# A change to a kernel

A Trainium2 kernel in raw Bass. Each change is traced through the code before it is run; then its result is given, and at the end why.

## The inputs

From the reference program:

~~~python
kernel_name = 'mk_conv_seq_d2_conv_nchw192_914bc8'
~~~

The reference program's inputs, by name, type and shape:

~~~text
x: float32 [8, 192, 64, 64]
L0_conv_ln_w: float32 [192]
L0_conv_ln_b: float32 [192]
L0_conv_in_proj_w: float32 [384, 192]
L0_conv_conv_w: float32 [192, 1, 3, 3]
L0_conv_conv_b: float32 [192]
L0_conv_x_proj_w: float32 [4, 20, 192]
L0_conv_dt_proj_w: float32 [4, 192, 12]
L0_conv_dt_proj_b: float32 [4, 192]
L0_conv_A_log: float32 [4, 192, 4]
L0_conv_Ds: float32 [4, 192]
L0_conv_out_norm_w: float32 [192]
L0_conv_out_norm_b: float32 [192]
L0_conv_out_proj_w: float32 [192, 192]
L1_conv_g_w: float32 [96, 192]
L1_conv_g_b: float32 [96]
L1_conv_theta_w: float32 [96, 192]
L1_conv_theta_b: float32 [96]
L1_conv_phi_w: float32 [96, 192]
L1_conv_phi_b: float32 [96]
L1_conv_W_w: float32 [192, 96]
L1_conv_W_b: float32 [192]
~~~

## The kernel

This version passes the check below. Parts that the changes do not touch are left out, as marked.

~~~python
from contextlib import ExitStack
import numpy as np
import concourse.bass as bass
from concourse import mybir
F32 = mybir.dt.float32
F32R = mybir.dt.float32r
ALU = mybir.AluOpType
ACT = mybir.ActivationFunctionType
AX = mybir.AxisListType
B, C, HH, WW = 8, 192, 64, 64
L = HH * WW
P = 128
R = C - P
NS, RANK, K = 4, 12, 4
O = 96
T = 512
NCH = L // T
RPC = T // WW
# ... lines 19 to 21 left out
LO = 32
ORDER = (0, 2, 1, 3)
EV = 2 * NCH
# ... lines 25 to 28 left out
MT = L // P
MP = MT // 2
NU = 4 * NCH
# ... lines 32 to 34 left out
def build(nc, nb, x, vec, w_in, w_x, w_dt, sel, fold, ident, w_out, w_att, gb, w_w, out):
# ... lines 36 to 38 left out
    with ctx:
        def sb(name, shape, dt=F32, where=ctx):
            return where.enter_context(nc.sbuf_tensor(name, shape, dt))
# ... lines 42 to 49 left out
        aty = ExitStack()
        pf = sb("pf", [P, 2, 2, T], where=aty)
        ph = sb("ph", [P, 2, 2, T], F32R, where=aty)
        pl = sb("pl", [P, 2, 2, T], F32R, where=aty)
        nmx = sb("nmx", [P, 4], where=aty)
        rcol = sb("rcol", [P, 4], where=aty)
        rbt = sb("rbt", [P, 4, O], where=aty)
# ... lines 57 to 63 stand in the diff
        ux = ExitStack()
# ... lines 65 to 72 stand in the diff
        dsum = sb("dsum", [P, 2])
        eps = sb("eps", [P, 1])
# ... lines 75 to 99 left out
        vx = ExitStack()
        gth = sb("gth", [P, MT, O + 1], F32R, where=vx)
        gtl = sb("gtl", [P, MT, O + 1], F32R, where=vx)
        yt = sb("yt", [P, 2, T], where=vx)
        sqb = sb("sqb", [P, T], where=vx)
# ... lines 105 to 111 stand in the diff
        fa = sb("fa", [P, 2, T], where=vx)
        lnx = ExitStack()
        da = sb("da", [P, T], where=lnx)
        db = sb("db", [R, T], where=lnx)
        sqa = sb("sqa", [P, T], where=lnx)
        lnv = sb("lnv", [P, T], where=lnx)
# ... lines 118 to 127 stand in the diff
        xhl = [sb(f"xhl{i}", [P, T], F32R, where=scx) for i in range(2)]
        za = sb("za", [P, 2, T], where=scx)
# ... lines 130 to 139 left out
        ps = ctx.enter_context(nc.psum_tensor("ps", [P, 8, T], F32))
        rden = nc.dram_tensor("rden", [T], F32, kind="Internal").ap()
        ct = nc.dram_tensor("ct", [4 * NS, L], F32, kind="Internal").ap()
        rows = [nc.dram_tensor(f"rows{i}", [NS, T], F32, kind="Internal").ap() for i in range(2)]
# ... lines 144 to 147 left out
        def barrier(eng, b, n):
            eng.sem_inc(mark, 1)
            eng.drain().then_inc(stage_done, 1)
# ... lines 151 to 157 stand in the diff
            "xdbl_ready", "xd_ready", "xhi_ready", "xlo_ready", "xs_ready", "c_stored0", "c_stored1", "c_loaded0", "c_loaded1", "dtpre_ready", "soft_ready", "res_ready", "sp_ready",
            "dt_ready", "du_ready", "dA_ready", "rows_saved", "b_loaded0", "b_loaded1", "cbc_ready", "dbu_ready", "scan_link",
            "hc_ready", "summed", "y0_added", "y1_added", "zero_h",
# ... lines 161 to 167 stand in the diff
                 (wo1[0:R, R:C], w_out[P:C, 0:P]), (wo1[0:R, 0:R], w_out[P:C, P:C]),
                 (wa0[:, :], w_att[0:P]), (wa1[0:R, :], w_att[P:C]), (wa1[R:R + 1, 2 * O:3 * O], gb), (ww[:, :], w_w), (wdt[0:NX + 1, :].rearrange("p (k n) -> p k n", n=2 * P)[:, 0::2, :], w_dt.rearrange("p (k n) -> p k n", n=2 * P)[:, 0::2, :])]
        wk = w_x.rearrange("p (k n) -> p k n", n=64)
        for w, rows_ in ((wx0, slice(0, P)), (wx1, slice(P, 2 * P))):
            for s, k in enumerate((0, 2)):
# ... lines 173 to 178 left out
        for i, kk in enumerate((1, 3)):
# ... lines 180 to 182 left out
        for row in (RANK + NS, R + RANK + NS):
            LOADS.append((gate[row:row + NS, 0, 0:NT * P], c_sel))
        for dst, src in ((slice(0, P), slice(0, P)), (slice(P, P + R), slice(3 * P, 3 * P + R)), (slice(P + R, 2 * P), slice(P, P + R)),
                         (slice(2 * P, 3 * P), slice(2 * P, 3 * P))):
# ... lines 187 to 196 left out
        def run_project(eng, step, early=None):
# ... lines 198 to 217 left out
        def run_attend(eng, attend):
            attend(0, 0, False, True)
            with eng.Fori(0, (NCH - 2) // 2) as cc:
# ... lines 221 to 231 stand in the diff
            for dst, src in LOADS:
                sp.dma_start(dst, src).then_inc(s_load, 16)
            sp.wait_ge(s_load, NL)
            barrier(sp, 0, -1)
            def load(im, i, c, q):
                sp.wait_ge(S["x_free"], i + 1)
                sl = bass.ds(c * T, T)
                sp.dma_start(xa[:, q, :], xr[im, 0:P, sl]).then_inc(S[f"x_loaded{q}"], 16)
                sp.dma_start(xb[0:R, q, :], xr[im, P:C, sl]).then_inc(S[f"x_loaded{q}"], 16)
            for q in range(2):
                load(0, q, q, q)
            with sp.Fori(0, nb) as b:
# ... lines 244 to 250 left out
                def body(at, par, g, before, now, nxt, after):
                    k, c = now
                    if at < EV:
                        sp.wait_ge(S["xd_ready"], b * EV + (at + 1))
                        src = xd[RANK:RANK + NS, :]
                    else:
# ... lines 257 to 259 left out
                        src = xsf[m:m + NS, bass.ds(c * T, T)]
# ... lines 261 to 273 left out
                    if at >= EV:
# ... lines 275 to 278 left out
                        for m, row in ((0, RANK + NS), (2 * NS, R + RANK + NS)):
                            m += NS * (k // 2)
                            src = ct[m:m + NS, :].rearrange("r (h w) -> r h w", w=WW)[:, :, c * RPC:(c + 1) * RPC]
                            dst = xhl[par][row:row + NS, :].bitcast(F32).rearrange("p (h w) -> p h w", w=RPC)
                            sp.dma_start(dst, src).then_inc(S[f"c_loaded{par}"], 16)
# ... lines 284 to 290 left out
                def store(c):
                    sp.wait_ge(S["fin_ready"], (b * NCH + c) * 2 + 4)
                    sl = bass.ds(c * T, T)
                    sp.dma_start(outr[b, 0:P, sl], fa[:, 0, :]).then_inc(S["out_stored"], 16)
                    sp.dma_start(outr[b, P:C, sl], fa[0:R, 1, :]).then_inc(S["out_stored"], 16)
                def attend(c, par, before, nxt):
                    i = b * NCH + c
                    d = b * (NCH - 1) + c
                    if before:
                        sp.wait_ge(S["yraw_ready"], i + 1)
                        sp.dma_start(dcol[:, :], yraw[O:O + 1, :].rearrange("o (p j) -> o p j", j=4)).then_inc(S["den_loaded"], 16)
# ... lines 302 to 314 stand in the diff
            for q in range(2):
                sp.wait_ge(S[f"x_loaded{q}"], nb * (32 * NCH) + 32)
        @block.tensor
        def _(pe):
# ... lines 319 to 321 left out
            mm(ps[0:1, 0, 0:3 * P], vecs[0:R, V_LNB + 1:V_LNB + 2], win1[0:R, :], start=False, stop=True).then_inc(S["bias_row"], 1)
            barrier(pe, 0, -1)
            def mean_of(bank, a, r, s):
                mm(ps[:, bank, :], avg[:, :], a, start=True, stop=False)
                mm(ps[:, bank, :], avg[:, :], r, start=False, stop=True).then_inc(S[s], 1)
            def first_mean(q, im):
                pe.wait_ge(S[f"x_loaded{q}"], im * (32 * NCH) + 32)
                pe.wait_ge(S["xb_zero"], im + 1)
# ... lines 330 to 338 left out
            with pe.Fori(0, nb) as b:
# ... lines 340 to 343 left out
                def remainder(c):
# ... lines 345 to 348 left out
                    for j in range(6):
                        src = padi[1][:, bass.ds(c * RPC + j // 2, RPC), 2 * (j % 2):2 * (j % 2) + WW]
                        m = mm(flat(ps[:, 5, :]), tapw[:, j, :], src, start=(j == 0), stop=(j == 5))
                    m.then_inc(S["rem_ready"], 1)
                def step(c, par, which):
# ... lines 354 to 369 left out
                    if "c" in which:
                        last = isinstance(c, int) and c > NCH
# ... lines 372 to 379 left out
                def dtproj(k, c, at, g):
# ... lines 381 to 386 left out
                    src = xd[:, :] if at < EV else xsf[0:R, c * T:(c + 1) * T]
# ... lines 388 to 390 left out
                def spread(q, k, c, at, g):
# ... lines 392 to 396 left out
                    for e in range(2):
                        j = 2 * q + e
                        src = flat(xhl[at % 2][:, :]) if at < EV else xhl[at % 2][:, :].rearrange("p (h w) -> p w h", w=RPC)
# ... lines 400 to 472 left out
                def early(n):
# ... lines 474 to 491 left out
                i_0 = b * NCH
# ... lines 493 to 511 stand in the diff
                    n = (b * 2 + 1) * NCH + (c + 1)
                    q = 1 - par
                    if "n" in which:
                        mm(ps[:, 0, :], avg[:, :], pad0[:, bass.ds((c + 1) * T, T)], start=True, stop=False)
                        pe.wait_ge(S["yt_ready"], j + 1)
                        if isinstance(c, int) and c < 0:
                            pe.wait_ge(S["rows_zero"], b * 4 + 6)
                            pe.wait_ge(S["row_one"], b + 2)
# ... lines 520 to 529 left out
                    early = "p" in which and not (isinstance(c, int) and c == 0)
# ... lines 531 to 533 left out
                    if "p" in which:
# ... lines 535 to 542 left out
                        for t in range(T // P):
                            dst = ps[:, 5, t * P:t * P + O]
# ... lines 545 to 551 left out
                def theta(c, i, before):
                    if before:
                        pe.wait_ge(S["fin_ready"], i * 2 - 2)
                    theta_of(pad0[:, bass.ds(c * T, T)], pad1[0:R, bass.ds(c * T, T)])
                def shift(i):
                    pe.wait_ge(S["nmx_ready"], i + 1)
# ... lines 558 to 591 stand in the diff
                        q = mm(ps[:, 7, t:t + 1], yraw[O:O + 1, t * P:(t + 1) * P], eye[O:O + 1, O:O + 1],
                               start=True, stop=True)
                    q.then_inc(S["den_ready"], 1)
                def spread_den(i):
                    pe.wait_ge(S["rden_ready"], i + 1)
# ... lines 597 to 599 left out
                def output(i, part, bank=7):
                    if part == 0:
                        pe.wait_ge(S["yn_ready"], i + 2)
                    elif bank == 7:
                        pe.wait_ge(S["fin_ready"], i * 2 + 3)
                    lo, hi = ((0, P), (P, C))[part]
                    mm(ps[0:hi - lo, bank, :], ww[:, lo:hi], yn[:, :], start=True, stop=True).then_inc(S["wy_ready"], 1)
                i_0 = b * NCH
# ... lines 608 to 644 stand in the diff
                first_mean(1, b + 1)
                output(last, 0)
                output(last, 1, 6)
        @block.scalar
        def _(act):
            A = act.activation
# ... lines 651 to 653 left out
            act.wait_ge(S["consts_set"], 1)
            A(negA[:, :], negA[:, :], ACT.Exp).then_inc(S["consts_set"], 1)
            act.wait_ge(S["bias_row"], 1)
            A(win1[R:R + 1, :], ps[0:1, 0, 0:3 * P], ACT.Copy)
            barrier(act, 0, -1)
            def squares(n):
                act.wait_ge(S["dev_ready"], n * 2 + 2)
                A(sqa[:, :], da[:, :], ACT.Square).then_inc(S["sq_ready"], 1)
                A(sqb[0:R, :], db[:, :], ACT.Square).then_inc(S["sq_ready"], 1)
# ... lines 663 to 669 left out
            with act.Fori(0, nb) as b:
# ... lines 671 to 779 left out
                def early(n):
# ... lines 781 to 807 left out
                def split_theta(i, par):
                    act.wait_ge(S["theta_ready"], i + 1)
# ... lines 810 to 816 stand in the diff
                    if "n" in which:
                        squares(n)
                        deviation(n)
                    if "p" in which:
                        act.wait_ge(S["x1_ready"], i * 2 + 2)
# ... lines 822 to 846 stand in the diff
                    for mp in range(MP):
                        s = i * MP + mp
                        if mp == LAG and before:
                            read_sum(i - 1)
                        act.wait_ge(S["st_ready"], s + 1)
                        act.wait_ge(S["pl_ready"], s + 1)
                        A(pf[:, mp % 2, :, :], ps[:, 2 * (mp % 2):2 * (mp % 2) + 2, :], ACT.Exp)\
                            .then_inc(S["pf_ready"], 1)
                        if mp == 0 and nxt:
                            split_theta(i + 1, 1 - par)
# ... lines 857 to 863 stand in the diff
                squares((b + 1) * (2 * NCH))
                deviation((b + 1) * (2 * NCH))
        @block.gpsimd
        def _(pool):
            for t in (win1[:, :], wo1[:, :], wa1[:, :], wx0[:, :], wx1[:, :], wdt[:, :], foldw[:, :], skip1[:, :], eye1[:, :], selr[:, :].bitcast(F32), gate[:, 0, 0:NT * P]):
                pool.memset(t, 0.0).then_inc(S["pads_set"], 1)
# ... lines 870 to 872 left out
            pool.memset(xb[:, :, :], 0.0).then_inc(S["xb_zero"], 1)
            barrier(pool, 0, -1)
            def zero_rows(n, one, tiles):
                for t in tiles:
                    pool.memset(t, 0.0).then_inc(S["rows_zero"], 1)
                pool.wait_ge(S["rows_zero"], n)
                pool.sem_inc(mark, 1)
                pool.memset(nb_[R:R + 1, :], 1.0).then_inc(S["row_one"], 1)
                pool.wait_ge(S["row_one"], one)
                pool.sem_inc(mark, 1)
            zero_rows(2, 1, (sqb[R:P, :], nb_[R:P, :]))
            with pool.Fori(0, nb) as b:
# ... lines 885 to 940 left out
                def set_row(n, t, v):
# ... lines 942 to 953 stand in the diff
        def _(dve):
            TT, TS, STT = dve.tensor_tensor, dve.tensor_scalar, dve.scalar_tensor_tensor
            dve.wait_ge(s_load, NL)
            TS(negA[:, :], vecs[:, V_A:V_A + K * NT], ALOG_MAX, None, ALU.min).then_inc(S["consts_set"], 1)
            for r in range(2):
                dve.tensor_reduce(dsum[:, r:r + 1], vecs[:, V_DS + 4 * r:V_DS + 4 * r + 4], AX.X, ALU.add)\
                    .then_inc(S["dsum_set"], 1)
            dve.wait_ge(S["dsum_set"], 2)
            TS(skip0[:, :], eye[:, :], dsum[:, 0:1], None, ALU.mult)
            TS(skip1[R:P, :], eye[R:P, :], dsum[R:P, 1:2], None, ALU.mult)
            TS(eye1[R:P, :], eye[R:P, :], 1.0, None, ALU.mult)
            dve.wait_ge(S["consts_set"], 2)
            TS(negA[:, :], negA[:, :], -1.0, None, ALU.mult)
            dve.wait_ge(S["bias_row"], 1)
            TS(win0[:, :], win0[:, :], vecs[:, V_LNW:V_LNW + 1], None, ALU.mult)
            TS(win1[0:R, :], win1[0:R, :], vecs[0:R, V_LNW + 1:V_LNW + 2], None, ALU.mult)
# ... lines 970 to 976 stand in the diff
            def link(ins, name, n):
                ins.then_inc(S[name], 1)
                dve.wait_ge(S[name], n)
            def deviate(n, srca, srcb):
                dve.wait_ge(S["mean_ready"], n + 1)
                TT(da[:, :], srca, ps[:, 0, :], ALU.subtract).then_inc(S["dev_ready"], 1)
                TT(db[:, :], srcb, ps[0:R, 0, :], ALU.subtract).then_inc(S["dev_ready"], 1)
# ... lines 984 to 988 left out
            def first_norm(im):
                dve.wait_ge(S["rstd_ready"], im * (4 * NCH) + 2)
                TT(na[:, :], da[:, :], rstd[:, :], ALU.mult).then_inc(S["norm_ready"], 1)
                TT(nb_[0:R, :], db[:, :], rstd[0:R, :], ALU.mult).then_inc(S["norm_ready"], 1)
            first_deviate(0)
            first_norm(0)
            with dve.Fori(0, nb) as b:
                def convolve(c):
                    w = b * NCH + c
                    acc = chunk(u[:, 0], c, 0)
                    for n in range(8):
                        t = n if n < 4 else n + 1
                        dy, dx = t // 3, t % 3
                        src = padi[0][:, bass.ds(c * RPC + dy, RPC), dx:dx + WW]
# ... lines 1003 to 1006 left out
                def step(c, par, which):
# ... lines 1008 to 1033 left out
                    if "u" in which:
                        w = b * NCH + (c - 3)
                        dve.wait_ge(S["cs_ready"], w * 3 + 3)
                        sl = bass.ds((c - 3) * T, T)
# ... lines 1038 to 1040 left out
                dve.sem_inc(S["scan_set"], 1)
# ... lines 1042 to 1087 left out
                def early(n):
# ... lines 1089 to 1103 left out
                i_0 = b * NCH
                dve.memset(mx[:, :, 0:1], -3.0e38).then_inc(S["mx_link"], 1)
# ... lines 1106 to 1115 stand in the diff
                def step(c, par, which):
                    i, j = b * NCH + c, b * NCH + (c + 1)
                    n = (b * 2 + 1) * NCH + (c + 1)
                    if "n" in which:
                        dve.wait_ge(S["gated_ready"], j * 2 + 2)
                        deviate(n, pad0[:, bass.ds((c + 1) * T, T)], yt[0:R, 1 - par, :])
                        if not isinstance(c, int) or c + 2 < NCH:
                            add_rem(c + 2, par)
                    if "p" in which:
# ... lines 1125 to 1127 left out
                        TT(na[:, :], ps[:, 2, :], xa[:, par, :], ALU.add).then_inc(S["x1_ready"], 1)
                        TT(nb_[0:R, :], ps[0:R, 3, :], xb[0:R, par, :], ALU.add).then_inc(S["x1_ready"], 1)
                        dve.wait_ge(S["x1_ready"], i * 2 + 2)
                        dve.sem_inc(S["x_free"], 1)
                        early = not (isinstance(c, int) and c == 0)
# ... lines 1133 to 1135 left out
                    if "n" in which:
                        dve.wait_ge(S["rstd_ready"], n * 2 + 2)
                        at = j * 2
                        STT(da[:, :], da[:, :], vecs[:, V_ONW:V_ONW + 1], rstd[:, :], ALU.mult, ALU.mult).then_inc(S["mix_link"], 1)
                        STT(db[:, :], db[:, :], vecs[0:R, V_ONW + 1:V_ONW + 2], rstd[0:R, :], ALU.mult, ALU.mult)\
                            .then_inc(S["mix_link"], 1)
                        sl = bass.ds((c + 1) * T, T)
                        dve.wait_ge(S["mix_link"], at + 1)
                        STT(oa[:, :], da[:, :], vecs[:, V_ONB:V_ONB + 1], gate[:, 0, sl], ALU.add, ALU.mult)\
                            .then_inc(S["gated_ready"], 1)
                        dve.wait_ge(S["mix_link"], at + 2)
                        STT(ob[0:R, :], db[:, :], vecs[0:R, V_ONB + 1:V_ONB + 2], gate[0:R, 1, sl], ALU.add, ALU.mult)\
                            .then_inc(S["gated_ready"], 1)
# ... lines 1149 to 1155 stand in the diff
                        TT(gtl[:, gs, 0:O], ps[:, 5, :].rearrange("p (t n) -> p t n", n=P)[:, :, 0:O],
                           gth[:, gs, 0:O].bitcast(F32), ALU.subtract).then_inc(S["gtl_ready"], 1)
                        if early:
                            early_top(c - 1, 2, 1 + par, 6)
                            early_top(c - 1, 3, 1 + par, 7)
                            dve.wait_ge(S["top_read"], i_0 * NU + c * 4 + 2)
                            dve.wait_ge(S["mx_link"], i_0 + c)
# ... lines 1163 to 1177 stand in the diff
                    if first:
                        dve.wait_ge(S["mx_link"], i + NCH)
# ... lines 1180 to 1198 stand in the diff
                    dve.wait_ge(S["inv_link"], b + 1)
                    for t in range(4):
                        m = TS(rbt[:, t, :], avg[:, 0:O], 0.0, rcol[:, t:t + 1], ALU.mult, ALU.add)
                    m.then_inc(S["rden_ready"], 1)
                def divide_last(i):
                    dve.wait_ge(S["rb_ready"], b + 1)
                    TT(yn[:, :], yraw[0:O, :], ps[0:O, 7, :], ALU.mult).then_inc(S["yn_ready"], 1)
                def finish(c, i, part, bank=7):
# ... lines 1207 to 1210 left out
                    STT(fa[0:hi, part, :], ps[0:hi, bank, :], vecs[0:hi, V_WB + part:V_WB + part + 1],
                        (pad0, pad1)[part][0:hi, bass.ds(c * T, T)], ALU.add, ALU.add).then_inc(S["fin_ready"], 1)
                i_0 = b * NCH
# ... lines 1214 to 1221 stand in the diff
                            if mp > 0 and FIRST_TOP[mp] == NU and FIRST_TOP[mp - 1] < NU:
                                negate(i + 1, c + 1)
                        low_exp(mp, i * MP + mp)
                        if before:
                            if mp == DEN_AT:
# ... lines 1227 to 1231 left out
                            if mp == WR_AT:
# ... lines 1233 to 1235 left out
                negate(i_0, 0, True)
# ... lines 1237 to 1242 stand in the diff
                finish(NCH - 1, last, 0)
                finish(NCH - 1, last, 1, 6)
def kernel(x, L0_conv_ln_w, L0_conv_ln_b, L0_conv_in_proj_w, L0_conv_conv_w, L0_conv_conv_b, L0_conv_x_proj_w,
# ... lines 1246 to 1258 left out
    ds, al, cw = f(L0_conv_Ds), f(L0_conv_A_log), f(L0_conv_conv_w).reshape(C, 9)
# ... lines 1260 to 1273 left out
    for k in range(K):
        w_x[:C, 64 * k:64 * k + NX] = w_x[:C, 64 * k + LO:64 * k + LO + NX] = xp[k].T
        both = np.concatenate([dp[k].T, np.zeros((2 * NS, C), np.float32), db[k][None]], 0)
# ... lines 1277 to 1300 left out
~~~

## The check

Each version is built for the chip and then run in the instruction-level simulator with its race detector on. The run must end, and the outputs must be finite and agree with the reference within bounds. A version can fail by a data race, a semaphore race, a deadlock, NaN or inf, wrong values, a read of memory that it has not written, or a refusal by the build. The simulator fills memory that was never written with NaN and refuses most reads of bytes that still belong to an earlier tile. The race detector takes semaphore waits and drains, with what follows from them, as order. Queue order serves between TensorE's matmuls and transposes, except in the row-tile case below; on another engine it does not order a compute instruction's write after an earlier compute instruction's read, whatever the distance. It also counts as data races, when nothing orders them, two engines on one PSUM bank and 32-partition quadrant, reads included; two matmuls from different row tiles of one tiling mode into one bank and quadrant; and two Pool instructions in which different Q7 cores both read or both write the same 16 partitions, the cores being counted from each operand's start partition. A wait on an engine's compute instruction covers its earlier compute instructions. Most reads of SBUF or PSUM bytes last written under another tensor's name are refused, padding included.

## Change 1, to the kernel above

~~~diff
--- before.py
+++ after.py
@@ -57,7 +57,7 @@
         yraw = sb("yraw", [O + 1, T], where=aty)
         nmr = sb("nmr", [P, 4], F32R, where=aty)
         dcol = sb("dcol", [P, 4], where=aty)
-        rdb = sb("rdb", [O, T], where=aty)
+        rdb = sb("rdb", [O + 1, T], where=aty)
         yn = sb("yn", [O, T], where=aty)
         aty.close()
         gate = sb("gate", [P, 2, L])
@@ -65,8 +65,8 @@
         u = sb("u", [P, 2, L], where=ux)
         ux.close()
         kx = ExitStack()
-        phh = sb("phh", [O + 1, L], F32R, where=kx)
-        phl = sb("phl", [O + 1, L], F32R, where=kx)
+        ph1 = sb("ph1", [P, L], F32R, where=kx)
+        ph2 = sb("ph2", [P, L], F32R, where=kx)
         ctx.push(kx)
         vecs = sb("vecs", [P, NV])
         negA = sb("negA", [P, K * NT])
@@ -105,7 +105,9 @@
         nb_ = sb("nb", [P, T], where=vx)
         ob = sb("ob", [P, T], where=vx)
         thf = sb("thf", [O, T], where=vx)
-        thc = [[sb(f"thc{q}{i}", [O + 1, T], F32R, where=vx) for i in range(2)] for q in range(2)]
+        th1 = [sb(f"th1{q}", [P, T], F32R, where=vx) for q in range(2)]
+        thx = [sb(f"thx{q}", [P, T], F32R, where=vx) for q in range(2)]
+        thy = [sb("thy0", [P, T], F32R, where=vx)]
         mx = sb("mx", [P, 4, NU // 4], where=vx)
         xa = sb("xa", [P, 2, T], where=vx)
         xb = sb("xb", [P, 2, T], where=vx)
@@ -118,10 +120,14 @@
         rstd = sb("rstd", [P, T], where=lnx)
         na = sb("na", [P, T], where=lnx)
         oa = sb("oa", [P, T], where=lnx)
+        tapw = sb("tapw", [P, 6, P], where=lnx)
+        with ExitStack() as at_phf:
+            thy.append(sb("thy1", [P, T], F32R, where=at_phf))
         phf = sb("phf", [O, T], where=lnx)
+        with ExitStack() as at_zs:
+            ph3 = sb("ph3", [P, L // 2], F32R, where=at_zs)
         zs = sb("zs", [P, 2, T], where=lnx)
         cs = sb("cs", [P, 2, T], where=lnx)
-        tapw = sb("tapw", [P, 6, P], where=lnx)
         lnx.close()
         vx.close()
         scx = ExitStack()
@@ -151,7 +157,7 @@
             eng.wait_ge(stage_done, b * (5 * stages) + (5 * (n + 1) + 5))
             eng.sem_inc(mark, 1)
         S = {n: sem(n) for n in (
-            "pads_set", "rows_zero", "row_one", "xb_zero", "bias_row", "consts_set", "dsum_set", "borders_set", "scan_set", "att_set", "thc_set", "mx_link",
+            "pads_set", "rows_zero", "row_one", "xb_zero", "bias_row", "consts_set", "dsum_set", "borders_set", "scan_set", "att_set", "mx_link",
             "x_loaded0", "x_loaded1", "x_free", "mean_ready", "dev_ready", "sq_ready", "var_ready", "rstd_ready",
             "norm_ready", "z_ready", "xc_ready", "zs_ready", "gate_ready", "tap_ready",
             "conv_link", "conv_ready", "tapw_ready", "rem_ready", "rem_free", "cs_ready", "u_ready",
@@ -161,7 +167,7 @@
             "yt_ready", "mix_link", "gated_ready", "mixed", "x1_ready", "phi_ready", "phf_ready", "phh_ready", "phl_ready",
             "gt_ready", "gth_ready", "gtl_ready",
             "theta_ready", "thf_ready", "thh_ready", "thl_ready", "top_ready", "top_read", "nmx_ready", "shift_ready",
-            "thc_ready", "st_ready", "pf_ready", "ph_ready", "pl_ready", "pv_ready", "yraw_ready", "den_ready", "inv_link", "rden_ready",
+            "thc_ready", "thx_ready", "top_half", "s1_done", "s2_done", "ph3_ready", "sum4_read", "sum5_read", "st_ready", "pf_ready", "ph_ready", "pl_ready", "pv_ready", "yraw_ready", "den_ready", "inv_link", "rden_ready",
             "rb_ready", "den_loaded", "den_saved", "rb_loaded", "shift_loaded", "yn_ready", "wy_ready", "fin_ready", "out_stored")}
         block = ctx.enter_context(nc.Block())
         LOADS = [(vecs[:, :], vec), (foldw[:, R:P], fold), (eye[:, :], ident), (wo0[:, R:C], w_out[0:P, 0:P]), (wo0[:, 0:R], w_out[0:P, P:C]),
@@ -221,11 +227,12 @@
                 for e in range(2):
                     attend(cc * 2 + (1 + e), (1 + e) % 2, True, True)
             attend(NCH - 1, 1, True, False)
-        TOPS = [0] + [2] * 4 + [3] * 8 + [0] * 3
+        TOPS = [0] * 2 + [2] + [3] * 10 + [0] * 3
         FIRST_TOP = [sum(TOPS[:m]) for m in range(MP)]
         assert sum(TOPS) == NU
         LAG = 2
-        DEN_AT, RB_AT, WY_AT, WR_AT = 5, 8, 10, 12
+        DEN_AT, RB_AT, WY_AT, WR_AT = 5, 8, 13, 15
+        LOW, UP = slice(0, R), slice(R, P)
         @block.sync
         def _(sp):
             sp.wait_ge(S["pads_set"], 11)
@@ -302,13 +309,13 @@
                         sp.wait_ge(S["rden_ready"], i)
                         sp.dma_start(rden.rearrange("(p j) -> p j", j=4), rcol[:, :]).then_inc(S["den_saved"], 16)
                         sp.wait_ge(S["den_saved"], d * 16)
-                        sp.dma_start(rdb[:, :], rden.unsqueeze(0).to_broadcast([O, T])).then_inc(S["rb_loaded"], 16)
+                        sp.dma_start(rdb[0:O, :], rden.unsqueeze(0).to_broadcast([O, T])).then_inc(S["rb_loaded"], 16)
                         store(c - 1)
                     if nxt:
                         sp.wait_ge(S["nmx_ready"], i + 2)
                         for t in range(4):
-                            sp.dma_start(thc[1 - par][0][O:O + 1, t * P:(t + 1) * P].bitcast(F32), nmr[:, t:t + 1].bitcast(F32))\
-                                .then_inc(S["shift_loaded"], 16)
+                            for row in (thx[1 - par][LO:LO + 1, t * P:(t + 1) * P], thy[1 - par][O:O + 1, t * P:(t + 1) * P]):
+                                sp.dma_start(row.bitcast(F32), nmr[:, t:t + 1].bitcast(F32)).then_inc(S["shift_loaded"], 16)
                 run_attend(sp, attend)
                 store(NCH - 1)
             sp.wait_ge(S["out_stored"], nb * (32 * NCH) + 32)
@@ -493,19 +500,26 @@
                 def theta_of(xa_, xb_):
                     mm(ps[0:O, 7, :], wa0[:, 0:O], xa_, start=True, stop=False)
                     mm(ps[0:O, 7, :], wa1[0:R, 0:O], xb_, start=False, stop=True).then_inc(S["theta_ready"], 1)
-                def top(j, i, par, t, m, bank):
-                    if j == 0:
-                        pe.wait_ge(S["thh_ready"], i + 1)
-                    pe.wait_ge(S["top_read"], i * NU + (j + 1))
-                    mm(ps[:, bank, :], thc[par][0][0:O, t * P:(t + 1) * P], phh[0:O, bass.ds(m * T, T)],
-                       start=True, stop=True).then_inc(S["top_ready"], 1)
+                def top(j, i, c, par, rows):
+                    n = b * (NU * (NCH - 1)) + c * NU + (j + 1)
+                    t, m = j // (NU // 4), j % (NU // 4)
+                    if rows == LOW:
+                        if j == 0:
+                            pe.wait_ge(S["thh_ready"], i + 1)
+                            pe.wait_ge(S["thl_ready"], i * 4 + 1)
+                        pe.wait_ge(S["top_read"], i * NU + (j + 1))
+                    else:
+                        pe.wait_ge(S["top_half"], n)
+                    q = mm(ps[:, 6 + j % 2, :], th1[par][rows, t * P:(t + 1) * P], ph1[rows, m * T:(m + 1) * T],
+                           start=(rows == LOW), stop=(rows == UP))
+                    q.then_inc(S["top_half" if rows == LOW else "top_ready"], 1)
                 def early_top(c, t):
                     m = c - 1
                     if t == 0:
                         pe.wait_ge(S["phh_ready"], i_0 + c)
                         pe.wait_ge(S["thh_ready"], i_0 + 1)
                     pe.wait_ge(S["top_read"], i_0 * NU + m * 4 + (t + 1))
-                    mm(ps[:, 6 + t % 2, :], thc[0][0][0:O, t * P:(t + 1) * P], phh[0:O, bass.ds(m * T, T)],
+                    mm(ps[:, 6 + t % 2, :], th1[0][0:O, t * P:(t + 1) * P], ph1[0:O, bass.ds(m * T, T)],
                        start=True, stop=True).then_inc(S["top_ready"], 1)
                 def step(c, par, which):
                     i, j = b * NCH + c, b * NCH + (c + 1)
@@ -558,34 +572,82 @@
                     for t in range(4):
                         q = mm(ps[O:O + 1, 7, t * P:(t + 1) * P], nmx[:, t:t + 1], eye[:, :], start=True, stop=True)
                     q.then_inc(S["shift_ready"], 1)
-                def scores(mp, c, i, par, first):
+                def scores_1(mp, c, i, par, first, j=None):
                     s = i * MP + mp
-                    if mp == 0 and first:
+                    if mp == 0 and not first:
+                        pe.wait_ge(S["thl_ready"], i * 4 + 4)
+                        pe.wait_ge(S["thx_ready"], i + 1)
+                        pe.wait_ge(S["shift_loaded"], b * (128 * (NCH - 1)) + (c * 128 + 128))
+                    pe.wait_ge(S["pf_ready"], s + 1)
+                    bank = 2 * (mp % 2)
+                    one, other = slice(2 * mp * P, (2 * mp + 1) * P), slice((2 * mp + 1) * P, (2 * mp + 2) * P)
+                    t1, tx = th1[par], thx[par]
+                    def low(n):
+                        if n < 2:
+                            return mm(ps[:, bank, :], (ph1, ph2)[n][LOW, one], t1[LOW, :], start=(n == 0), stop=False)
+                        return scores_0(mp, par, 0)
+                    def up(n):
+                        if n < 2:
+                            return mm(ps[:, bank + 1, :], (ph1, ph2)[n][UP, other], (t1, tx)[n][UP, :], start=(n == 0), stop=False)
+                        return scores_0(mp, par, 1)
+                    if j is not None:
+                        top(j, i + 1, c, 1 - par, LOW)
+                    for n in range(2 if mp == 0 and first else 3):
+                        if j is None:
+                            low(n)
+                            q = up(n)
+                        else:
+                            up(n)
+                            q = low(n)
+                    q.then_inc(S["s1_done"], 1)
+                    if j is not None:
+                        top(j, i + 1, c, 1 - par, UP)
+                def scores_0(mp, par, e, stop=False):
+                    rows = (slice(0, LO + 1), slice(R, O + 1))[e]
+                    return mm(ps[:, 2 * (mp % 2) + e, :], ph3[rows, mp * P:(mp + 1) * P], (thx, thy)[e][par][rows, :], start=False, stop=stop)
+                def scores_2(mp, i, par, first):
+                    pe.wait_ge(S["s1_done"], i * MP + (mp + 1))
+                    bank = 2 * (mp % 2)
+                    one, other = slice(2 * mp * P, (2 * mp + 1) * P), slice((2 * mp + 1) * P, (2 * mp + 2) * P)
+                    t1, tx = th1[par], thx[par]
+                    early = mp == 0 and first
+                    mm(ps[:, bank, :], ph1[UP, one], t1[UP, :], start=False, stop=False)
+                    mm(ps[:, bank + 1, :], ph1[LOW, other], t1[LOW, :], start=False, stop=False)
+                    mm(ps[:, bank, :], ph2[UP, one], tx[UP, :], start=False, stop=not early)
+                    q = mm(ps[:, bank + 1, :], ph2[LOW, other], t1[LOW, :], start=False, stop=not early)
+                    if early:
+                        q.then_inc(S["s2_done"], 1)
+                        shift(i)
+                        pe.wait_ge(S["s2_done"], b + 1)
                         pe.wait_ge(S["thc_ready"], b + 1)
-                    elif mp == 0:
-                        pe.wait_ge(S["thl_ready"], i + 1)
-                        pe.wait_ge(S["shift_loaded"], b * (64 * (NCH - 1)) + (c * 64 + 64))
-                    pe.wait_ge(S["pf_ready"], s + 1)
-                    for e in range(2):
-                        m = 2 * mp + e
-                        dst = ps[:, 2 * (mp % 2) + e, :]
-                        kk = phh[:, m * P:(m + 1) * P]
-                        mm(dst, kk, thc[par][0][:, :], start=True, stop=False)
-                        mm(dst, phl[:, m * P:(m + 1) * P], thc[par][0][:, :], start=False, stop=False)
-                        q = mm(dst, kk, thc[par][1][:, :], start=False, stop=True)
+                        scores_0(mp, par, 0, True)
+                        q = scores_0(mp, par, 1, True)
                     q.then_inc(S["st_ready"], 1)
-                def weigh(mp, i):
+                def weigh(mp, e, i, c, par=0, j=None):
                     s = i * MP + mp
-                    pe.wait_ge(S["pl_ready"], s + 3)
-                    if mp == 0:
-                        pe.wait_ge(S["yraw_ready"], i + 1)
-                    for e in range(2):
-                        m = 2 * mp + e
-                        dst = ps[0:O + 1, 4, :]
-                        mm(dst, gth[:, m, :], ph[:, mp % 2, e, :], start=(m == 0), stop=False)
-                        mm(dst, gtl[:, m, :], ph[:, mp % 2, e, :], start=False, stop=False)
-                        q = mm(dst, gth[:, m, :], pl[:, mp % 2, e, :], start=False, stop=(m == MT - 1))
-                    q.then_inc(S["pv_ready"], 1)
+                    if e == 0:
+                        pe.wait_ge(S["pl_ready"], s + 3)
+                        if mp == 0:
+                            pe.wait_ge(S["sum4_read"], i + 1)
+                            pe.wait_ge(S["sum5_read"], i + 1)
+                    m = 2 * mp + e
+                    def half(n, bank, rows):
+                        g, p = ((gth, ph), (gtl, ph), (gth, pl))[n]
+                        return mm(ps[0:O + 1, bank, :], g[rows, m, :], p[rows, mp % 2, e, :],
+                                  start=(m == 0 and n == 0), stop=(m == MT - 1 and n == 2))
+                    if j is not None:
+                        top(j, i + 1, c, 1 - par, LOW)
+                    for n in range(3):
+                        if j is None:
+                            half(n, 4, LOW)
+                            q = half(n, 5, UP)
+                        else:
+                            half(n, 5, UP)
+                            q = half(n, 4, LOW)
+                    if e == 1:
+                        q.then_inc(S["pv_ready"], 1)
+                    if j is not None:
+                        top(j, i + 1, c, 1 - par, UP)
                 def turn_den(i):
                     pe.wait_ge(S["yraw_ready"], i + 2)
                     for t in range(4):
@@ -608,37 +670,41 @@
                 def attend(c, par, before, nxt):
                     i = i_0 + c
                     for mp in range(MP):
-                        scores(mp, c, i, par, not before)
+                        blocks = list(range(FIRST_TOP[mp], FIRST_TOP[mp] + TOPS[mp])) if nxt else []
+                        third = blocks.pop(0) if len(blocks) == 3 else None
+                        blocks += [None] * (2 - len(blocks))
+                        scores_1(mp, c, i, par, not before, third)
+                        if mp >= LAG:
+                            weigh(mp - LAG, 0, i, c, par, blocks[0])
+                        elif before:
+                            weigh(mp - LAG + MP, 0, i - 1, c)
+                        scores_2(mp, i, par, not before)
                         if mp == 0 and nxt:
                             theta(c + 1, i + 1, before)
-                        blocks = range(FIRST_TOP[mp], FIRST_TOP[mp] + TOPS[mp]) if nxt else ()
-                        for j in blocks[:2]:
-                            top(j, i + 1, 1 - par, j // (NU // 4), j % (NU // 4), 5 + j % 2)
                         if mp >= LAG:
-                            weigh(mp - LAG, i)
+                            weigh(mp - LAG, 1, i, c, par, blocks[1])
                         elif before:
-                            weigh(mp - LAG + MP, i - 1)
-                        for j in blocks[2:]:
-                            top(j, i + 1, 1 - par, j // (NU // 4), j % (NU // 4), 5 + j % 2)
+                            weigh(mp - LAG + MP, 1, i - 1, c)
                         if before:
                             if mp == WY_AT:
                                 if nxt:
                                     pe.wait_ge(S["thf_ready"], i + 2)
+                                    pe.wait_ge(S["top_read"], (i + 1) * NU + (NU + 2))
                                 output(i - 1, 0)
                             if mp == WR_AT:
                                 output(i - 1, 1)
                 for t in range(4):
                     early_top(NCH, t)
                 pe.wait_ge(S["att_set"], b * 4 + 4)
-                pe.wait_ge(S["thc_set"], b * 2 + 2)
-                pe.wait_ge(S["thl_ready"], i_0 + 1)
-                shift(i_0)
+                pe.wait_ge(S["thl_ready"], i_0 * 4 + 4)
+                pe.wait_ge(S["thx_ready"], i_0 + 1)
                 run_attend(pe, attend)
                 last = i_0 + (NCH - 1)
                 pe.wait_ge(S["pf_ready"], last * MP + (MP + 1))
                 first_mean(0, b + 1)
                 for mp in range(MP - LAG, MP):
-                    weigh(mp, last)
+                    for e in range(2):
+                        weigh(mp, e, last, NCH - 1)
                 turn_den(last)
                 first_var(b + 1)
                 spread_den(last)
@@ -810,7 +876,8 @@
                     A(thf[:, :], ps[0:O, 7, :], ACT.Identity, bias=vecs[0:O, V_TB:V_TB + 1])\
                         .then_inc(S["thf_ready"], 1)
                     act.wait_ge(S["thf_ready"], i + 1)
-                    A(thc[par][0][0:O, :], thf[:, :], ACT.Copy).then_inc(S["thh_ready"], 1)
+                    A(th1[par][0:O, :], thf[:, :], ACT.Copy).then_inc(S["thh_ready"], 1)
+                    A(thx[par][R:O, :], thf[R:O, :], ACT.Copy).then_inc(S["thx_ready"], 1)
                 def step(c, par, which):
                     i, j = b * NCH + c, b * NCH + (c + 1)
                     n = (b * 2 + 1) * NCH + (c + 1)
@@ -822,25 +889,33 @@
                         A(pad0[:, bass.ds(c * T, T)], na[:, :], ACT.Copy)
                         A(pad1[0:R, bass.ds(c * T, T)], nb_[0:R, :], ACT.Copy)
                         act.wait_ge(S["phi_ready"], i + 1)
+                        act.wait_ge(S["ph3_ready"], i * 2 + 2)
                         A(phf[:, :], ps[0:O, 4, :], ACT.Identity, bias=vecs[0:O, V_PB:V_PB + 1])\
                             .then_inc(S["phf_ready"], 1)
                         act.wait_ge(S["phf_ready"], i + 1)
-                        A(phh[0:O, bass.ds(c * T, T)], phf[:, :], ACT.Copy).then_inc(S["phh_ready"], 1)
+                        A(ph1[0:O, bass.ds(c * T, T)], phf[:, :], ACT.Copy).then_inc(S["phh_ready"], 1)
                         act.wait_ge(S["gt_ready"], i + 1)
                         A(gth[:, bass.ds(c * 4, 4), 0:O], ps[:, 5, :].rearrange("p (t n) -> p t n", n=P)[:, :, 0:O],
                           ACT.Copy).then_inc(S["gth_ready"], 1)
+                        A(ph1[O:P, bass.ds(c * T, T)], phf[R:O, :], ACT.Copy)
+                        A(ph2[O:P, bass.ds(c * T, T)], phf[LO:R, :], ACT.Copy)
+                        blocks = phf[0:LO, :].rearrange("p (a e k) -> p a e k", e=2, k=P)
+                        for e in range(2):
+                            A(ph3[e * R:e * R + LO, bass.ds(c * (2 * P), 2 * P)].rearrange("p (a k) -> p a k", k=P), blocks[:, :, e, :], ACT.Copy)\
+                                .then_inc(S["ph3_ready"], 1)
                         act.wait_ge(S["phl_ready"], i + 2)
                         if isinstance(c, int) and c == 0:
                             split_theta(i, 0)
                 run_mix(act, step)
                 def take_shift(i, par):
-                    act.wait_ge(S["thl_ready"], i + 1)
+                    act.wait_ge(S["thl_ready"], i * 4 + 4)
                     act.wait_ge(S["shift_ready"], b + 1)
-                    A(thc[par][0][O:O + 1, :], ps[O:O + 1, 7, :], ACT.Copy).then_inc(S["thc_ready"], 1)
+                    A(thx[par][LO:LO + 1, :], ps[O:O + 1, 7, :], ACT.Copy)
+                    A(thy[par][O:O + 1, :], ps[O:O + 1, 7, :], ACT.Copy).then_inc(S["thc_ready"], 1)
                 def read_sum(i):
                     act.wait_ge(S["pv_ready"], i * MP + (MP + 2))
                     act.wait_ge(S["yn_ready"], i + 1)
-                    A(yraw[:, :], ps[0:O + 1, 4, :], ACT.Copy).then_inc(S["yraw_ready"], 1)
+                    A(yraw[:, :], ps[0:O + 1, 4, :], ACT.Copy).then_inc(S["sum4_read"], 1)
                 i_0 = b * NCH
                 def attend(c, par, before, nxt):
                     i = i_0 + c
@@ -857,7 +932,6 @@
                         act.wait_ge(S["pf_ready"], s + 3)
                         act.wait_ge(S["pv_ready"], s + 1)
                         A(ph[:, mp % 2, :, :], pf[:, mp % 2, :, :], ACT.Copy).then_inc(S["ph_ready"], 1)
-                act.wait_ge(S["thc_set"], b * 2 + 2)
                 take_shift(i_0, 0)
                 run_attend(act, attend)
                 read_sum(i_0 + (NCH - 1))
@@ -942,12 +1016,12 @@
                     pool.memset(t.bitcast(F32), v).then_inc(S["att_set"], 1)
                     pool.wait_ge(S["att_set"], b * 4 + (n + 1))
                     pool.sem_inc(mark, 1)
-                set_row(0, phh[O:O + 1, :], 1.0)
-                set_row(1, phl[O:O + 1, :], 0.0)
                 barrier(pool, b, 0)
                 pool.memset(xb[R:P, :, :], 0.0).then_inc(S["xb_zero"], 1)
                 pool.wait_ge(S["xb_zero"], b + 2)
                 pool.sem_inc(mark, 1)
+                set_row(0, ph3[LO:LO + 1, :], 1.0)
+                set_row(1, ph3[O:O + 1, :], 1.0)
                 set_row(2, gth[:, :, O:O + 1], 1.0)
                 set_row(3, gtl[:, :, O:O + 1], 0.0)
         @block.vector
@@ -970,7 +1044,7 @@
             for name, n in (("x_free", 2), ("fin_ready", 2), ("gated_ready", 2), ("norm_ready", 2), ("gate_ready", 1), ("tap_ready", 1), ("rem_free", 1), ("u_ready", 1),
                             ("xlo_ready", 1), ("dt_ready", 1), ("hc_ready", 3), ("cbc_ready", 4), ("summed", 3), ("y0_added", 1),
                             ("y1_added", 1), ("rows_saved", 16), ("scan_link", 6), ("dbu_ready", 4), ("du_ready", 2), ("dtpre_ready", 1), ("phl_ready", 1), ("gtl_ready", 1),
-                            ("top_read", 2), ("pf_ready", 2), ("yraw_ready", 1), ("shift_loaded", 64), ("pv_ready", 2), ("pl_ready", 2),
+                            ("top_read", 2), ("pf_ready", 2), ("yraw_ready", 1), ("shift_loaded", 128), ("ph3_ready", 2), ("sum4_read", 1), ("sum5_read", 1), ("pv_ready", 2), ("pl_ready", 2),
                             ("yn_ready", 1), ("out_stored", 32)):
                 dve.sem_inc(S[name], n)
             barrier(dve, 0, -1)
@@ -1106,10 +1180,12 @@
                 def add_rem(c, q):
                     TT(flat(yt[0:R, q, :]), flat(gate[R:P, 1, bass.ds(c * T, T)]), chunk(ycol, c, 1, R, P), ALU.add)\
                         .then_inc(S["yt_ready"], 1)
-                def low_theta(i, par):
-                    dve.wait_ge(S["thh_ready"], i + 1)
-                    TT(thc[par][1][0:O, :], thf[:, :], thc[par][0][0:O, :].bitcast(F32), ALU.subtract)\
-                        .then_inc(S["thl_ready"], 1)
+                def low_theta(i, par, n):
+                    if n == 0:
+                        dve.wait_ge(S["thh_ready"], i + 1)
+                    dst = (th1[par][O:P, :], thx[par][O:P, :], thx[par][0:LO, :], thy[par][R:O, :])[n]
+                    src = slice(*((R, O), (LO, R), (0, LO), (0, LO))[n])
+                    TT(dst, thf[src, :], th1[par][src, :].bitcast(F32), ALU.subtract).then_inc(S["thl_ready"], 1)
                 def early_top(m, t, col, bank):
                     dve.wait_ge(S["top_ready"], i_0 * NU + m * 4 + (t + 1))
                     dve.tensor_reduce(mx[:, t, col:col + 1], ps[:, bank, :], AX.X, ALU.max).then_inc(S["top_read"], 1)
@@ -1149,7 +1225,7 @@
                     if "p" in which:
                         sl = bass.ds(c * T, T)
                         dve.wait_ge(S["phh_ready"], i + 1)
-                        TT(phl[0:O, sl], phf[:, :], phh[0:O, sl].bitcast(F32), ALU.subtract)\
+                        TT(ph2[0:O, sl], phf[:, :], ph1[0:O, sl].bitcast(F32), ALU.subtract)\
                             .then_inc(S["phl_ready"], 1)
                         dve.wait_ge(S["gth_ready"], i + 1)
                         gs = bass.ds(c * 4, 4)
@@ -1163,15 +1239,14 @@
                             TT(mx[:, :, 0:1], mx[:, :, 0:1], mx[:, :, 1 + par:2 + par], ALU.max)\
                                 .then_inc(S["mx_link"], 1)
                         else:
-                            low_theta(i, 0)
+                            for n in range(4):
+                                low_theta(i, 0, n)
                 add_rem(0, 0)
-                for q in range(2):
-                    dve.memset(thc[q][1][O:O + 1, :].bitcast(F32), 0.0).then_inc(S["thc_set"], 1)
                 run_mix(dve, step)
                 def top(j, i):
                     dve.wait_ge(S["top_ready"], i * NU + (j + 1))
                     t, m = j // (NU // 4), j % (NU // 4)
-                    dve.tensor_reduce(mx[:, t, m:m + 1], ps[:, 5 + j % 2, :], AX.X, ALU.max)\
+                    dve.tensor_reduce(mx[:, t, m:m + 1], ps[:, 6 + j % 2, :], AX.X, ALU.max)\
                         .then_inc(S["top_read"], 1)
                 def negate(i, c, first=False):
                     dve.wait_ge(S["top_read"], i * NU + NU + 2)
@@ -1180,19 +1255,25 @@
                         dve.tensor_reduce(nmx[:, :], mx[:, :, 0:4], AX.X, ALU.max, negate=True)\
                             .then_inc(S["nmx_ready"], 1)
                     else:
-                        dve.wait_ge(S["shift_loaded"], b * (64 * (NCH - 1)) + c * 64)
+                        dve.wait_ge(S["shift_loaded"], b * (128 * (NCH - 1)) + c * 128)
                         dve.tensor_reduce(nmr[:, :], mx[:, :, :], AX.X, ALU.max, negate=True)\
                             .then_inc(S["nmx_ready"], 1)
                 def low_exp(mp, s):
                     dve.wait_ge(S["ph_ready"], s + 1)
                     TT(pl[:, mp % 2, :, :], pf[:, mp % 2, :, :], ph[:, mp % 2, :, :].bitcast(F32), ALU.subtract)\
                         .then_inc(S["pl_ready"], 1)
+                def read_sum(i):
+                    dve.wait_ge(S["pv_ready"], i * MP + (MP + 2))
+                    dve.tensor_copy(rdb[:, :], ps[0:O + 1, 5, :]).then_inc(S["sum5_read"], 1)
+                    dve.wait_ge(S["sum4_read"], i + 2)
+                    dve.wait_ge(S["sum5_read"], i + 2)
+                    TT(yraw[:, :], yraw[:, :], rdb[:, :], ALU.add).then_inc(S["yraw_ready"], 1)
                 def invert(c):
                     dve.wait_ge(S["den_loaded"], b * (16 * (NCH - 1)) + (c * 16 + 16))
                     dve.reciprocal(rcol[:, :], dcol[:, :]).then_inc(S["rden_ready"], 1)
                 def divide(c):
                     dve.wait_ge(S["rb_loaded"], b * (16 * (NCH - 1)) + (c * 16 + 16))
-                    TT(yn[:, :], yraw[0:O, :], rdb[:, :], ALU.mult).then_inc(S["yn_ready"], 1)
+                    TT(yn[:, :], yraw[0:O, :], rdb[0:O, :], ALU.mult).then_inc(S["yn_ready"], 1)
                 def invert_last(i):
                     dve.wait_ge(S["den_ready"], b + 1)
                     dve.reciprocal(rcol[:, :], ps[:, 7, 0:4]).then_inc(S["inv_link"], 1)
@@ -1214,8 +1295,10 @@
                 def attend(c, par, before, nxt):
                     i = i_0 + c
                     for mp in range(MP):
-                        if mp == 1 and nxt:
-                            low_theta(i + 1, 1 - par)
+                        if 1 <= mp <= 4 and nxt:
+                            low_theta(i + 1, 1 - par, mp - 1)
+                        if mp == LAG and before:
+                            read_sum(i - 1)
                         if nxt:
                             for j in range(FIRST_TOP[mp], FIRST_TOP[mp] + TOPS[mp]):
                                 top(j, i + 1)
@@ -1237,6 +1320,7 @@
                 run_attend(dve, attend)
                 last = i_0 + (NCH - 1)
                 first_deviate(b + 1)
+                read_sum(last)
                 invert_last(last)
                 divide_last(last)
                 first_norm(b + 1)
~~~

### Trace

1. The hunks in order.
- `rdb` goes from O to O+1 rows. `phh`/`phl` become `ph1`/`ph2` [128, 4096] F32R.
- `thc` becomes `th1`, `thx`, `thy`. `thy1` lies over `phf`, `ph3` (8192 B) over `zs`+`cs`, and `tapw` moves earlier.
- Semaphores: `thc_set` is dropped; `thx_ready`, `top_half`, `s1_done`, `s2_done`, `ph3_ready`, `sum4_read` and `sum5_read` are added.
- `TOPS`, `WY_AT`=13 and `WR_AT`=15 change. On SP, the shift goes by 8 DMAs (128) into `thx` row 32 and `thy` row 96.
- PE: tops move from banks 5/6 to 6/7 as two 64-row halves. Scores are split into `scores_1`, `scores_2` and `scores_0`. `weigh` is split over banks 4/5. `shift` moves inside `scores_2`.
- ACT: extra copies into `ph1`, `ph2`, `ph3` and `thx`; `read_sum` now increments `sum4_read`.
- Pool: rows of ones go to `ph3`, after the barrier.
- DVE: the initial counts change, `low_theta` has four parts, tops read 6/7, and a new `read_sum` increments `yraw_ready`.

2. Does the score algebra hold? `ph1`·`th1` gives high·high over 96 rows, plus high·low for rows 64:96 (rows 96:128). `ph2` LOW with `t1` gives low·high for 0:64. `ph2` UP with `tx` gives low·high for 64:96 and high·low for 32:64. `ph3` with `thx`/`thy` gives high·low for 0:32 and the shift. Every term occurs once per bank. In `ph3`, chunk c uses columns 256c, blocks (a,e), so mp = 2c+a, which matches `mp * P`.

3. Are all rows read also written under their own name? `th1`: 0:96 by ACT, 96:128 by DVE part 0. `thx`: 64:96 by ACT, 96:128 and 0:32 by DVE, row 32 by ACT or DMA. `thy`: 64:96 by DVE, row 96 by ACT or DMA. `ph3` is read at 0:33 and 64:97: ACT writes 0:32 and 64:96, Pool writes 32 and 96, and PE waits `att_set`. Starts are 0/32/64/96. No gap appears.

4. Does `thy1` over `phf` race? At chunk 1, DVE writes it after `thh_ready`, which follows ACT's copies in the mix and PE's theta. PE had waited on DVE's late `top_read`, which comes after DVE's reads of `phf`. Rewriting `phf` in a later mix chunk meets ACT's own earlier reads, and `act.wait_ge(S["ph3_ready"], i * 2 + 2)`, from 2 at the start, covers them. That is ordered.

5. Do different row tiles meet in one bank? `scores_1` puts LOW in the first bank and UP in the second, and `scores_2` swaps them after `s1_done >= i*16+mp+1`. The early case waits `s2_done` before `scores_0`. Tops wait `top_half` between halves: the first has n=1, and the last of image 0 has 6*32+32=224, the number of tops issued in that image. `weigh` keeps LOW in bank 4 and UP in bank 5. These are ordered.

6. Does bank 7 clash? Theta writes it at mp 0. The first top waits `thh_ready`, after ACT has read theta. `output` at mp 13 waits `top_read >= (i+1)*32+34`, that is 2 initially plus all (i+2)*32 reads. Tops end at mp 12, so the wait can be met. After `shift`, PE waits `thc_ready`, which follows ACT's read of bank 7.

7. Can tops block DVE? At a three-top iteration, the third block of PE needs the read of the first, which DVE reaches after `low_exp(mp-1)`. That needs only `weigh(mp-3)` and exp(mp-1), both issued before. No cycle is formed.

8. `sum4_read` and `sum5_read` start at 1. `weigh(0, 0, i)` waits for i+1: chunk 0 needs 1, chunk 1 needs 2, and the last chunk of image 0 (i=7) needs 8. One increment comes from each chunk's reads, so these agree.

9. What does `yraw_ready` start from? The old initial list held `("pf_ready", 2), ("yraw_ready", 1), ("shift_loaded", 64)`. The new one reads `("pf_ready", 2), ("shift_loaded", 128), ("ph3_ready", 2), ("sum4_read", 1), ("sum5_read", 1)`. The entry for `yraw_ready` is gone, so it starts at 0. Its sole printed increment is the DVE add in `read_sum`, once per chunk; ACT's now goes to `sum4_read`.

10. Were the waits on it lowered? PE's `weigh` wait was replaced. SP keeps, unchanged and printed, `sp.wait_ge(S["yraw_ready"], i + 1)` under `if before`. `turn_den` keeps `pe.wait_ge(S["yraw_ready"], i + 2)` as context. Before the change, at image 0, c=1, the count was 1 initial plus 1 for chunk 0, so 2, equal to i+1=2. Now it is 1 after `read_sum(0)`.

11. Could the missing count arrive later? In chunk 1, DVE runs `read_sum(0)` at mp 2 and raises the semaphore to 1. The next increment is `read_sum(1)` at mp 2 of chunk 2. Before that, DVE must do its `DEN_AT`=5 work: `invert` waits `den_loaded` at 16 for chunk 0. The call line is left out, but only SP's `dcol` DMA raises that semaphore, and that DMA sits behind the wait for 2. So SP waits for the second sum, and DVE, before producing it, waits for SP. PE and ACT then run dry. A hidden spare increment would have made the old count too high, and the diff shows no new one.

12. Even apart from that cycle, `turn_den` for i=7 needs 9, while eight chunks give 8. That wait cannot be met either.

13. Other growth: the new theta set in `vx` has five tiles where there were four, 2048 B more. The remaining sizes cannot be totalled from the printed lines.

14. Weighing: layout, aliases, bank order and the other counters close. The lost starting count of `yraw_ready` stops SP and DVE on every schedule, in the second attention chunk of the first image. The forecast is a hang, with no earlier fault found.

Verdict before the run: it deadlocks (chance of passing: 3 in 100).

### Result

The version passed the check. It also gave the right result on a Trainium2 chip.

## Why change 1 passed

A near version failed with a data race:

~~~text
RaceCondition: Single-core race (core 0)
WRITE(phf) without proper synchronization with prior op READ(phf) which is Activation instruction #674, but this WRITE is only synchronized with Activation instructions through #673.
Prior Instruction I-8694 : ACT Activation out=[dt.float32r@ph1_set+396288:[[4096, 32], [1, 512]]] in=[dt.float32@phf_set+32768:[[512, 32], [1, 512]], 0, 1, 0] func=ActivationFunctionType.Copy 
[cut]
~~~

From that version to this one (the hunks that bear on the fault; 6 others are left out):

~~~diff
--- before.py
+++ after.py
@@ -168,5 +168,5 @@
             "gt_ready", "gth_ready", "gtl_ready",
             "theta_ready", "thf_ready", "thh_ready", "thl_ready", "top_ready", "top_read", "nmx_ready", "shift_ready",
-            "thc_ready", "thx_ready", "sum4_read", "sum5_read", "st_ready", "pf_ready", "ph_ready", "pl_ready", "pv_ready", "yraw_ready", "den_ready", "inv_link", "rden_ready",
+            "thc_ready", "thx_ready", "top_half", "s1_done", "s2_done", "ph3_ready", "sum4_read", "sum5_read", "st_ready", "pf_ready", "ph_ready", "pl_ready", "pv_ready", "yraw_ready", "den_ready", "inv_link", "rden_ready",
             "rb_ready", "den_loaded", "den_saved", "rb_loaded", "shift_loaded", "yn_ready", "wy_ready", "fin_ready", "out_stored")}
         block = ctx.enter_context(nc.Block())
@@ -850,4 +890,5 @@
                         A(pad1[0:R, bass.ds(c * T, T)], nb_[0:R, :], ACT.Copy)
                         act.wait_ge(S["phi_ready"], i + 1)
+                        act.wait_ge(S["ph3_ready"], i * 2 + 2)
                         A(phf[:, :], ps[0:O, 4, :], ACT.Identity, bias=vecs[0:O, V_PB:V_PB + 1])\
                             .then_inc(S["phf_ready"], 1)
@@ -861,5 +902,6 @@
                         blocks = phf[0:LO, :].rearrange("p (a e k) -> p a e k", e=2, k=P)
                         for e in range(2):
-                            A(ph3[e * R:e * R + LO, bass.ds(c * (2 * P), 2 * P)].rearrange("p (a k) -> p a k", k=P), blocks[:, :, e, :], ACT.Copy)
+                            A(ph3[e * R:e * R + LO, bass.ds(c * (2 * P), 2 * P)].rearrange("p (a k) -> p a k", k=P), blocks[:, :, e, :], ACT.Copy)\
+                                .then_inc(S["ph3_ready"], 1)
                         act.wait_ge(S["phl_ready"], i + 2)
                         if isinstance(c, int) and c == 0:
@@ -1003,5 +1045,5 @@
                             ("xlo_ready", 1), ("dt_ready", 1), ("hc_ready", 3), ("cbc_ready", 4), ("summed", 3), ("y0_added", 1),
                             ("y1_added", 1), ("rows_saved", 16), ("scan_link", 6), ("dbu_ready", 4), ("du_ready", 2), ("dtpre_ready", 1), ("phl_ready", 1), ("gtl_ready", 1),
-                            ("top_read", 2), ("pf_ready", 2), ("yraw_ready", 1), ("shift_loaded", 128), ("sum4_read", 1), ("sum5_read", 1), ("pv_ready", 2), ("pl_ready", 2),
+                            ("top_read", 2), ("pf_ready", 2), ("yraw_ready", 1), ("shift_loaded", 128), ("ph3_ready", 2), ("sum4_read", 1), ("sum5_read", 1), ("pv_ready", 2), ("pl_ready", 2),
                             ("yn_ready", 1), ("out_stored", 32)):
                 dve.sem_inc(S[name], n)
~~~

The easiest place to break was `phf` in the mix. The change gives ACT four new reads of it: copies into `ph1[O:P]`, `ph2[O:P]` and both `ph3` blocks. They come after the old read that `phh_ready` and DVE cover.

The near version's message names one: output `ph1_set+396288` = 96·4096 + 3072, so `ph1` rows from 96 in chunk 6, read from `phf` row 64. The racing write is cut; it is likely chunk 7's Identity into `phf`. Earlier chunks likely escaped because their "n" part, `squares` and `deviation`, leads ACT through a round trip by way of PE; the last chunk has none.

The passing version adds `.then_inc(S["ph3_ready"], 1)` on both last copies, a start of 2, and `act.wait_ge(S["ph3_ready"], i * 2 + 2)` before the write. For i=7 this asks 16 = 2 + 7·2, so all of chunk 6's copies are covered. The deciding rule is the check's: outside TensorE, queue order does not order a compute instruction's write after an earlier compute instruction's read, while a wait on an engine's compute instruction covers its earlier compute instructions.

`yraw_ready` also holds: it starts at 1, and DVE's `read_sum` adds one per chunk. SP needs 2 at c=1 and `turn_den` needs 9 = 1 + 8 at i=7.

The trace in hindsight. Step 9 went wrong. It says "The entry for `yraw_ready` is gone, so it starts at 0" and misquotes the added line. The diff prints `("top_read", 2), ("pf_ready", 2), ("yraw_ready", 1), ("shift_loaded", 128), ("ph3_ready", 2)`. Rereading that one line would have removed the finding.

Steps 10, 11 and 12 rest on it. After `read_sum(0)` the count is 2, not 1, so SP starts the `dcol` DMA and `invert` gets its 16. At the end the count is 9, not 8. Step 14 repeats the error as certain on every schedule.

Step 4 did reach the real risk and quoted the closing wait, but passed over it briefly. It did not test the last mix chunk, where no "n" part gives another order. The counts in steps 5, 6 and 8 recount correctly: 224 half tops per image, (i+2)·32 + 2 reads, and sums starting at 1.

To carry over. When a change adds late ACT reads of a scratch tile that is rewritten each trip, check that a semaphore covers the last read before the next write, above all in the last trip where other waits drop out. Recopy a changed initial-count line exactly before resting a deadlock on it.
